# A change to a kernel

A Trainium2 kernel in raw Bass. Each change is traced through the code before it is run; then its result is given, and at the end why.

## The inputs

The reference program's inputs, by name, type and shape:

~~~text
L0_attn_a_x: float32 [4, 1024, 512]
L0_attn_a_Wqkv: float32 [512, 1536]
L0_attn_a_bqkv: float32 [1536]
L0_attn_a_Wo: float32 [512, 512]
L0_attn_a_bo: float32 [512]
L0_attn_b_W_in: float32 [5152, 512]
L0_attn_b_conv_w: float32 [4608, 1, 4]
L0_attn_b_conv_b: float32 [4608]
L0_attn_b_z_bias: float32 [512]
L0_attn_b_D: float32 [32]
L0_attn_b_W_out: float32 [512, 512]
L0_ffn_Wr: float32 [512, 8]
L0_ffn_br: float32 [8]
L0_ffn_Wd: float32 [8, 512, 16]
L0_ffn_bd: float32 [8, 16]
L0_ffn_Wu: float32 [8, 16, 512]
L0_ffn_bu: float32 [8, 512]
~~~

## The kernel

This version passes the check below. Parts that the changes do not touch are left out, as marked.

~~~python
from contextlib import ExitStack
import concourse.bass as bass
from concourse import mybir
F32 = mybir.dt.float32
F32R = mybir.dt.float32r
BF16 = mybir.dt.bfloat16
ALU = mybir.AluOpType
ACT = mybir.ActivationFunctionType
AX = mybir.AxisListType
P = 128
NB = 4
# ... lines 12 to 17 stand in the diff
GROUPS = HEADS * HS // P
SCALE = float(HS) ** -0.5
# ... lines 20 to 34 left out
E, R = 8, 16
ER = E * R
ZC = ER + E
BONUS = 3.0 * (1.0 - 1 / 1250)
NH, NS, HD = 32, 64, 16
PAIRS = NH // 2
CONV_TILES = (D + 2 * NH * NS) // P
Z_TILE = CONV_TILES
A_ROW = (CONV_TILES + KT) * P
TAPS = 4
NC = L // P
EPS = 1e-5
# ... lines 47 to 49 left out
        self.sem, self.per = sem, per
    def wait(self, eng, n, k):
        eng.wait_ge(self.sem, n * self.per + (k + 1))
class Chain:
    def __init__(self, eng, sem, per, n):
        self.eng, self.sem, self.per, self.n, self.k = eng, sem, per, n, 0
    def done(self, ins):
        self.k += 1
        ins.then_inc(self.sem, 1)
    def wait(self):
        self.eng.wait_ge(self.sem, self.n * self.per + self.k)
    def link(self, ins):
        self.done(ins)
        self.wait()
    def end(self):
        assert self.k == self.per, (self.sem, self.k, self.per)
def bc(ap, axis, n):
    a = ap.unsqueeze(axis)
    s = list(a.shape)
    s[axis] = n
    return a.broadcast_to(s)
def hybrid_layer(nc, x, Wqkv, bqkv, Wo, bo, W_in, conv_w, conv_b, z_bias, Dskip, W_out,
                 Wr, br, Wd, bd, Wu, bu, out):
    with ExitStack() as ctx:
        def sb(name, shape, dt=F32, at=ctx):
            return at.enter_context(nc.sbuf_tensor(name, shape, dt))
        def sem(name):
            return ctx.enter_context(nc.semaphore(name))
        def signal(name, per):
            return Signal(sem(name), per)
        qk_dram = nc.dram_tensor("qk_split", (GROUPS, P, 2 * 2 * KT * P), F32, kind="Internal").ap()
        v_dram = nc.dram_tensor("v_split", (P, 2 * KT * D), F32, kind="Internal").ap()
# ... lines 82 to 84 left out
        X = sb("X", [P, TT, D])
        uh = sb("uh", [P, KT, L], F32R)
        ul = sb("ul", [P, KT, L], F32R)
        wsh = sb("wsh", [P, KT, D])
        win = sb("win", [P, 2, 2, 2, KT, P], F32R)
        ident = sb("ident", [P, P])
# ... lines 91 to 94 left out
        after = sb("after", [P, P], F32R)
        onesr = sb("onesr", [P, P], F32R)
        ones = sb("ones", [P, P])
        before = sb("before", [P, E, E])
        halfs = sb("halfs", [P, TT])
        headof = sb("headof", [P, 2])
        bqk = sb("bqk", [P, 2 * GROUPS])
        bvb = sb("bvb", [P, D])
        bob = sb("bob", [P, D])
        bz = sb("bz", [P, ZC])
        conv = sb("conv", [P, CONV_TILES, TAPS + 1])
        zb = sb("zb", [P, KT])
        nzb = sb("nzb", [P, KT])
# ... lines 108 to 110 left out
        wu = sb("wu", [P, D])
        bu3 = sb("bu3", [3 * E, D], F32R)
        stats = sb("stats", [P, TT, 6])
        mv = sb("mv", [P, TT, 2])
        veps = sb("veps", [P, TT])
        rstd = sb("rstd", [P, TT])
        xh = sb("xh", [P, 2, D])
        ps = ctx.enter_context(nc.psum_tensor("ps", [P, 8, HB], F32))
# ... lines 119 to 129 left out
        s_pre_lo = sem("s_pre_lo")
        s_pre_tr = sem("s_pre_tr")
# ... lines 132 to 147 stand in the diff
        ln_lo = signal("ln_lo", TT)
        v_pe = signal("v_pe", TT)
        v_done = signal("v_done", TT)
        w_pe = signal("w_pe", TT)
        w_add = signal("w_add", TT)
        qkw_in = sem("qkw_in")
        pj = signal("pj", 4)
        pj_hi = signal("pj_hi", 4)
        pj_lo = signal("pj_lo", 4)
        vg_done = signal("vg_done", 1)
# ... lines 158 to 160 left out
        a_max = signal("a_max", 16)
# ... lines 162 to 166 left out
        o_copied = signal("o_copied", 2)
        o_rec = signal("o_rec", 2)
# ... lines 169 to 177 stand in the diff
        u_add = signal("u_add", TT)
        al_pe = signal("al_pe", TT)
        al_dve = signal("al_dve", TT)
        sp_act = signal("sp_act", 3)
        a_dve = signal("a_dve", 1)
        dc_pe = signal("dc_pe", 1)
        dc_act = signal("dc_act", 1)
        s_xz = [sem(f"s_xz{i}") for i in range(2)]
        xz_pe = signal("xz_pe", 8)
        xz_act = signal("xz_act", 8)
        xz_dve = signal("xz_dve", 8)
        xt_pe = signal("xt_pe", KT)
        xt_act = signal("xt_act", KT)
        s_bc = [sem(f"s_bc{i}") for i in range(2)]
        cp_pool = signal("cp_pool", 1)
# ... lines 193 to 195 left out
        ar_pool = signal("ar_pool", 1)
        cd_act = signal("cd_act", 1)
        xp_pool = signal("xp_pool", 1)
        seg_pool = signal("seg_pool", 4)
        sel_pool = signal("sel_pool", 4)
        st_pool = signal("st_pool", 1)
# ... lines 202 to 220 left out
        s_xzc = sem("s_xzc")
        s_bcc = [sem(f"s_bcc{w}") for w in range(2)]
# ... lines 223 to 235 stand in the diff
        def start(eng, name):
            for s in SIGNALS_OF[name]:
                eng.sem_inc(s.sem, 1)
        PHASES = 8
        def barrier(eng, b, k):
            eng.sem_inc(s_tick, 1)
            eng.drain().then_inc(s_bar, 1)
            eng.wait_ge(s_bar, b * (5 * PHASES) + 5 * (k + 2))
            eng.sem_inc(s_tick, 1)
# ... lines 245 to 248 left out
        with ExitStack() as c:
# ... lines 250 to 255 left out
            bul = sb("bul", [3 * E, D], F32R, at=c)
            rows = X[:, :, :].rearrange("p (a k) d -> p a k d", a=2)
            vw = win[:, :, :, :, :, :].rearrange("p a w s k n -> p (a w s k n)").rearrange("p (s k n) -> p s k n", s=2, k=KT)
            wot = wsh
# ... lines 260 to 268 stand in the diff
            PR = sb("PR", [P, 2, 2, HB], at=c)
            mneg = sb("mneg", [P, 2, TT], at=c)
# ... lines 271 to 273 left out
        with ExitStack() as c:
            zf = sb("zf", [P, TT, ZC], at=c)
            gmx = sb("gmx", [P, TT], at=c)
            ge_ = sb("ge_", [P, TT, E], at=c)
            gex = sb("gex", [P, TT, E], at=c)
            gsum = sb("gsum", [P, TT], at=c)
            gr = sb("gr", [P, TT], at=c)
            gates = sb("gates", [P, TT, E], at=c)
            gt = sb("gt", [P, TT, E, E], at=c)
            gq = sb("gq", [P, TT, E, E], at=c)
            gq2 = sb("gq2", [P, TT, E, E], at=c)
            rank = sb("rank", [P, TT, E], at=c)
            selg = sb("selg", [P, TT, E], at=c)
            wexp = sb("wexp", [P, TT, E], at=c)
            w3 = sb("w3", [P, TT, 3 * E], F32R, at=c)
            hg = sb("hg", [P, TT, ER], at=c)
            hgT = sb("hgT", [P, 2, P], at=c)
            w3T = sb("w3T", [3 * E, 2, P], F32R, at=c)
        with ExitStack() as c:
            xT = sb("xT", [P, KT, L], at=c)
            zs = sb("zs", [P, KT, L], at=c)
            Xtok = sb("Xtok", [P, NC, D], at=c)
# ... lines 296 to 299 left out
                a_raw = sb("a_raw", [P, NC, NH], at=c2)
                a_abs = sb("a_abs", [P, NC, NH], at=c2)
            BT = sb("BT", [P, NC, P], at=c)
            LM = sb("LM", [P, 4, HB], at=c)
# ... lines 304 to 317 left out
            ah = sb("ah", [P, NC, NH], F32R, at=c)
            al = sb("al", [P, NC, NH], F32R, at=c)
            dec = sb("dec", [P, NC, NH], at=c)
            etot = sb("etot", [P, NC, NH], at=c)
        etmp = LM[:, 0:2, :].rearrange("p a c -> p (a c)")
        etmp2 = LM[:, 2:4, :].rearrange("p a c -> p (a c)")
# ... lines 324 to 327 left out
        def _(sp):
# ... lines 329 to 363 left out
            for g in range(GROUPS):
                for w in range(2):
                    for s, src in enumerate((uh, ul)):
                        at = ((w * 2 + s) * KT) * P
                        sp.dma_start(qk_dram[g, :, at:at + KT * P].rearrange("p (k n) -> p k n", k=KT),
                                     src[:, :, w * D + g * P:w * D + (g + 1) * P].bitcast(F32)).then_inc(s_pre_st, 16)
            for s in range(2):
                sp.dma_start(v_dram[:, s * KT * D:(s + 1) * KT * D].rearrange("p (k n) -> p k n", k=KT),
                             vw[:, s].bitcast(F32)).then_inc(s_pre_st, 16)
            sp.wait_ge(s_pre_act, KT)
# ... lines 374 to 384 stand in the diff
                        j = 2 * hf + hh
                        for w, dst, order in ((0, QS[hf], (0, 1, 0)), (1, KS[hf], (0, 0, 1))):
                            for r, part in enumerate(order):
                                sp.dma_start(dst[r * HS:(r + 1) * HS, hh, :].bitcast(F32),
                                             EV[w][part][j * HS:(j + 1) * HS, :].bitcast(F32)).then_inc(s_stack[hf][hh], 16)
# ... lines 390 to 410 left out
                barrier(sp, b, 1)
                barrier(sp, b, 2)
# ... lines 413 to 419 stand in the diff
                def pair_weights(j, par):
                    for w in range(2):
                        sp.dma_start(win[:, par, w].bitcast(F32).rearrange("p s k n -> p (s k n)"),
                                     in_dram[bass.ds(j + (KT + w * PAIRS), 1)].rearrange("a p f -> p (a f)")).then_inc(s_bc[par], 16)
# ... lines 424 to 440 left out
                sp.wait_ge(s_ysave, b * (PAIRS * 64) + (PAIRS * 64 + 64))
# ... lines 442 to 451 stand in the diff
            pe.sem_inc(s_pre_pe, KT + 1)
# ... lines 453 to 470 left out
            for k in range(KT):
                t = pe.transpose(ps[:, 4, k * NH:(k + 1) * NH], arow[:, k * P:(k + 1) * P], ident[0:NH, 0:NH])
            t.then_inc(s_pre_tr, 1)
            first_barrier(pe)
            def three(dst, hi_l, lo_l, hi_r, lo_r, first, last):
# ... lines 476 to 514 stand in the diff
                        w_add.wait(pe, sig_in, t - 3)
                    for k in range(KT):
                        i = pe.matmul(ps[:, t % 4, :], src[:, k, t * P:(t + 1) * P], wsh[:, k, :],
# ... lines 518 to 534 stand in the diff
                    if ch == 0:
                        pe.wait_ge(qkw_in, (b * 4 + g) * 16 + 16)
                    else:
                        pj_lo.wait(pe, b * 4 + g, ch)
# ... lines 539 to 621 left out
                pe.wait_ge(s_wsh, b * 32 + 16)
                row_product(OT, b * 2, b)
# ... lines 624 to 648 stand in the diff
                        i = pe.transpose(ps[:, 4 + 2 * (t % 2) + c // 4, (c % 4) * P:(c % 4 + 1) * P],
                                         xT[:, t, c * P:(c + 1) * P], ident[:, :])
                    i.then_inc(xt_pe.sem, 1)
                for t in range(2 * KT):
                    pe.wait_ge(s_xz[t % 2], (b * 4 + (t // 2 + 1)) * 16)
                    if t >= 2:
                        xz_dve.wait(pe, b, t - 1)
                    for c in range(2):
                        for k in range(KT):
# ... lines 658 to 665 stand in the diff
                        pe.wait_ge(s_bc[par], occ * 32 + 32)
# ... lines 667 to 765 left out
        def _(act):
# ... lines 767 to 787 left out
            def turn(n):
                for t in range(TT):
                    ln_tp.wait(act, n, t + 1)
                    act.copy(uh[:, :, t * P:(t + 1) * P],
# ... lines 792 to 805 stand in the diff
                def project_hi(g, ch, first):
# ... lines 807 to 813 left out
                    act.activation(EV[w][0][:, c * HB:(c + 1) * HB], ps[:, 7, :], ACT.Identity,
                                   bias=bqk[:, w * GROUPS:w * GROUPS + 1] if first else
# ... lines 816 to 841 left out
                turn(b * 4 + 2)
                al_dve.wait(act, b, TT)
                act.activation(a_abs[:, :, :], a_raw[:, :, :], ACT.Abs).then_inc(sp_act.sem, 1)
                sp_act.wait(act, b, 1)
# ... lines 846 to 869 stand in the diff
                        cp_pool.wait(act, n, 1)
                    bc_pe.wait(act, n, w + 1)
                    act.activation((Bt, Ct)[w][:, par, :], wide(2 * w), ACT.Identity, scale=cpt[:, par, w, TAPS - 1:TAPS],
                                   bias=cpt[:, par, w, TAPS:TAPS + 1]).then_inc(bc_act.sem, 1)
# ... lines 874 to 914 left out
        def _(dve):
# ... lines 916 to 929 left out
            with dve.Fori(0, 5) as i_:
                for par in range(2):
                    n = i_ * 2 + par
                    for r in range(KT):
                        dve.wait_ge(s_pre_hi, n * KT + (r + 1))
                        dve.tensor_tensor(tiles[:, par, r, 1, :, :], ps[:, par * KT + r, :].rearrange("p (k n) -> p k n", k=KT),
                                          tiles[:, par, r, 0, :, :].bitcast(F32), ALU.subtract).then_inc(s_pre_lo, 1)
            dve.wait_ge(s_pre_small, 3 + KT)
# ... lines 938 to 1016 stand in the diff
                    cols = slice(c * HB, (c + 1) * HB)
                    pj_hi.wait(dve, b * 4 + g, ch + 1)
                    dve.scalar_tensor_tensor(EV[w][1][:, cols], ps[:, 7, :],
                                             bqk[:, w * GROUPS:w * GROUPS + 1] if first else bqk[:, bass.ds(g + w * GROUPS, 1)],
                                             EV[w][0][:, cols].bitcast(F32), ALU.add, ALU.subtract).then_inc(pj_lo.sem, 1)
# ... lines 1022 to 1041 left out
                for last in (False, True):
                    with (dve.Fori(0, GROUPS - 1) if not last else ExitStack()) as i_:
                        g = GROUPS - 1 if last else i_
                        for hf in range(2):
# ... lines 1046 to 1054 left out
                                if u in (8, 9):
                                    invert(p, hf, 0, u - 8, 2)
# ... lines 1057 to 1070 stand in the diff
                dve.tensor_tensor(a_f[:, :, :], a_raw[:, :, :], a_abs[:, :, :], ALU.subtract).then_inc(s_ma, 1)
                dve.wait_ge(s_ma, b * 3 + 2)
                dve.tensor_copy(ah[:, :, :], a_f[:, :, :]).then_inc(s_ma, 1)
                dve.wait_ge(s_ma, b * 3 + 3)
                dve.tensor_tensor(al[:, :, :], a_f[:, :, :], ah[:, :, :].bitcast(F32), ALU.subtract).then_inc(a_dve.sem, 1)
                def taps(dst, src, par_of, ticks, sig):
                    for k in range(1, TAPS):
                        i = dve.scalar_tensor_tensor(dst[:, k:L], src[:, 0:L - k], par_of(TAPS - 1 - k),
                                                     dst[:, k:L], ALU.mult, ALU.add)
# ... lines 1080 to 1095 stand in the diff
                def conv_pair(n, par, w):
                    ch = Chain(dve, s_bcc[w], 2, n)
                    bc_act.wait(dve, n, w + 1)
                    taps((Bt, Ct)[w][:, par, :], wide(2 * w), lambda k: cpt[:, par, w, k:k + 1], ch, bc_dve)
# ... lines 1100 to 1132 left out
                for m in range(KT):
                    dve.scalar_tensor_tensor(xT[:, m, :], xT[:, m, :], dsk[:, m:m + 1], yT[:, m, :], ALU.mult, ALU.add).then_inc(s_gate, 1)
# ... lines 1135 to 1143 stand in the diff
            start(pool, "gpsimd")
            pool.sem_inc(s_pre_free, 2)
            fills = [(ident, 0.0), (identb, 0.0), (mask_ts, 0.0), (mask_st, 0.0), (tri, 1.0), (ones, 1.0),
# ... lines 1147 to 1169 left out
            with pool.Fori(0, 5) as i:
                for par in range(2):
# ... lines 1172 to 1176 left out
                    pool.sem_inc(s_pre_free, 1)
            first_barrier(pool)
# ... lines 1179 to 1191 stand in the diff
                barrier(pool, b, 0)
                def values(g, hf):
                    at = g * P + hf * 64
                    pool.tensor_copy(VG[:, :, hf * 64:(hf + 1) * 64],
                                     V[:, :, at:at + 64] if isinstance(g, int) else V[:, :, bass.ds(at, 64)]
                                     ).then_inc(vg_done.sem, 1)
# ... lines 1198 to 1204 left out
                for last in (False, True):
                    with (pool.Fori(0, GROUPS - 1) if not last else ExitStack()) as i_:
                        g = GROUPS - 1 if last else i_
                        for hf in range(2):
                            p = b * 8 + g * 2 + hf
                            for c in range(2):
# ... lines 1211 to 1213 left out
                                pool.tensor_tensor(dst, OS[hf * 64:(hf + 1) * 64, :], rec[hf * 64:(hf + 1) * 64, :], ALU.mult).then_inc(o_scaled.sem, 1)
                                until(o_scaled, p, c + 1)
                            if not last:
# ... lines 1217 to 1226 stand in the diff
                pool.memset(etot[:, 0, :], 0.0)
                barrier(pool, b, 4)
# ... lines 1229 to 1269 left out
                for last in (False, True):
                    with (pool.Fori(0, PAIRS // 2 - 1) if not last else ExitStack()) as i_:
                        j2 = PAIRS // 2 - 1 if last else i_
                        for par in range(2):
                            j = j2 * 2 + par
                            n = b * PAIRS + j
                            if not (last and par):
                                if par or last:
                                    until(bc_dve, n, 0)
# ... lines 1279 to 1286 stand in the diff
        "L0_ffn_Wr", "L0_ffn_br", "L0_ffn_Wd", "L0_ffn_bd", "L0_ffn_Wu", "L0_ffn_bu"]
def kernel(**inputs):
# ... lines 1289 to 1302 left out
~~~

## The check

Each version is built for the chip and then run in the instruction-level simulator with its race detector on. The run must end, and the outputs must be finite and agree with the reference within bounds. A version can fail by a data race, a semaphore race, a deadlock, NaN or inf, wrong values, a read of memory that it has not written, or a refusal by the build. The simulator fills memory that was never written with NaN and refuses most reads of bytes that still belong to an earlier tile.

## Change 1, to the kernel above

~~~diff
--- before.py
+++ after.py
@@ -12,6 +12,7 @@
 L = 1024
 D = 512
 TT = L // P
+HALF = TT // 2
 KT = D // P
 HB = 512
 HEADS, HS = 16, 32
@@ -132,16 +133,16 @@
         s_pre_small = sem("s_pre_small")
         s_bar = sem("s_bar")
         s_tick = sem("s_tick")
-        s_x = sem("s_x")
-        s_out = sem("s_out")
-        s_dve = sem("s_dve")
-        s_dvp = sem("s_dvp")
-        s_dvf = sem("s_dvf")
+        s_x = [sem(f"s_x{t}") for t in range(TT)]
+        s_out = [sem(f"s_out{t}") for t in range(TT)]
+        s_stats = sem("s_stats")
+        s_aggr = sem("s_aggr")
+        s_gates = sem("s_gates")
         s_wbig = sem("s_wbig")
         s_wsh = sem("s_wsh")
         s_y = sem("s_y")
-        ln_var = signal("ln_var", 1)
-        ln_rstd = signal("ln_rstd", 1)
+        ln_var = signal("ln_var", 2)
+        ln_rstd = signal("ln_rstd", 2)
         ln_xh = signal("ln_xh", TT)
         ln_tp = signal("ln_tp", TT)
         ln_hi = signal("ln_hi", TT)
@@ -169,9 +170,9 @@
         o_scaled = signal("o_scaled", 2)
         z_pe = signal("z_pe", TT)
         z_dve = signal("z_dve", TT)
-        g_in = signal("g_in", 1)
-        g_exp = signal("g_exp", 1)
-        g_w = signal("g_w", 1)
+        g_in = signal("g_in", 2)
+        g_exp = signal("g_exp", 2)
+        g_w = signal("g_w", 2)
         t_pe = signal("t_pe", TT)
         t_act = signal("t_act", TT)
         u_pe = signal("u_pe", TT)
@@ -223,13 +224,14 @@
         s_gate = sem("s_gate")
         s_kone = sem("s_kone")
         s_bias = sem("s_bias")
+        s_ze = sem("s_ze")
         gate = signal("gate", KT)
         SIGNALS_OF = {
-            "vector": [ln_var, ln_xh, ln_lo, v_done, w_add, pj_lo, a_max, o_copied, o_rec, z_dve, g_in, g_w, u_add,
+            "vector": [ln_var, ln_lo, v_done, w_add, pj_lo, a_max, o_copied, o_rec, z_dve, g_in, g_w, u_add,
                        al_dve, a_dve, xz_dve, bc_dve, scan, m_dve, y_mid, y_dve, gate],
             "scalar": [ln_hi, pj_hi, m_act, ex, g_exp, t_act, sp_act, dc_act, xz_act, xt_act, bc_act,
                        bt_act, ed_act, ds_act, dt_act, seg_act, cd_act],
-            "gpsimd": [ln_rstd, vg_done, o_scaled, cp_pool, ar_pool, xp_pool, seg_pool, sel_pool, st_pool],
+            "gpsimd": [ln_rstd, ln_xh, vg_done, o_scaled, cp_pool, ar_pool, xp_pool, seg_pool, sel_pool, st_pool],
             "tensor": [ln_tp, v_pe, w_pe, pj, a_pe, m_pe, st_pe, pv, z_pe, t_pe, u_pe, al_pe, dc_pe,
                        xz_pe, xt_pe, bc_pe, bt_pe, ed_pe, ds_pe, dt_pe, seg_pe, g_pe, yb_pe, ya_pe],
         }
@@ -260,9 +262,9 @@
         with ExitStack() as c:
             V = sb("V", [P, TT, D], at=c)
             VG = sb("VG", [P, TT, P], at=c)
+            OT = sb("OT", [P, GROUPS, L], at=c)
             with ExitStack() as c2:
                 wv = sb("wv", [P, 2, KT, D], F32R, at=c2)
-            OT = sb("OT", [P, GROUPS, L], at=c)
             QS = [sb(f"QS{i}", [STACK + 1, 2, L], F32R, at=c) for i in range(2)]
             KS = [sb(f"KS{i}", [STACK + 1, 2, L], F32R, at=c) for i in range(2)]
             EV = [[sb(f"EV{w}{i}", [P, L], F32R, at=c) for i in range(2)] for w in range(2)]
@@ -374,11 +376,20 @@
             sp.dma_start(wout_dram, wot[:, :, :].rearrange("p k n -> p (k n)")).then_inc(s_pre_st, 16)
             sp.wait_ge(s_pre_st, 16 * 20)
             first_barrier(sp)
+            def first_weights():
+                sp.dma_start(wv[:, :, :, :].bitcast(F32), v_dram.rearrange("p (s k n) -> p s k n", s=2, k=KT)).then_inc(s_wbig, 16)
+                sp.dma_start(win[:, 0].bitcast(F32).rearrange("p w s k n -> p (w s k n)"), qk_dram[0]).then_inc(qkw_in, 16)
+                sp.dma_start(wsh[:, :, :], Wo.rearrange("(k p) n -> p k n", p=P)).then_inc(s_wsh, 16)
+            for t in range(TT):
+                sp.sem_inc(s_out[t], 16)
+            first_weights()
             with sp.Fori(0, NB) as b:
-                sp.dma_start(X[:, :, :], x[b].rearrange("(t p) d -> p t d", p=P)).then_inc(s_x, 16)
-                sp.dma_start(wv[:, :, :, :].bitcast(F32), v_dram.rearrange("p (s k n) -> p s k n", s=2, k=KT)).then_inc(s_wbig, 16)
-                sp.dma_start(wsh[:, :, :], Wo.rearrange("(k p) n -> p k n", p=P)).then_inc(s_wsh, 16)
-                sp.dma_start(win[:, 0].bitcast(F32).rearrange("p w s k n -> p (w s k n)"), qk_dram[0]).then_inc(qkw_in, 16)
+                for t in range(TT):
+                    sp.wait_ge(s_out[t], b * 16 + 16)
+                    sp.dma_start(X[:, t, :], x[b, t * P:(t + 1) * P, :] if isinstance(b, int) else
+                                 x[bass.ds(b, 1), t * P:(t + 1) * P, :].rearrange("a p d -> p (a d)")).then_inc(s_x[t], 16)
+                sp.wait_ge(s_bar, b * (5 * PHASES) + 5)
+                sp.sem_inc(s_tick, 1)
                 barrier(sp, b, 0)
                 def stack(g, hf):
                     for hh in range(2):
@@ -413,7 +424,7 @@
                 sp.dma_start(wsh[:, :, :].rearrange("p k n -> p (k n)"), wout_dram).then_inc(s_wsh, 16)
                 barrier(sp, b, 3)
                 for t in range(2 * KT):
-                    r = t if t < KT else Z_TILE + t - KT
+                    r = (Z_TILE if t % 2 else 0) + t // 2
                     if t >= 2:
                         xz_pe.wait(sp, b, t - 1)
                     sp.dma_start(win[:, t % 2, 0].bitcast(F32).rearrange("p s k n -> p (s k n)"), in_dram[r]).then_inc(s_xz[t % 2], 16)
@@ -442,10 +453,18 @@
                 barrier(sp, b, 5)
                 sp.dma_start(yT, y_dram.rearrange("(m p) t -> p m t", p=P)).then_inc(s_y, 16)
                 barrier(sp, b, 6)
-                barrier(sp, b, 7)
-                sp.dma_start(out[b].rearrange("(t p) d -> p t d", p=P), X[:, :, :]).then_inc(s_out, 16)
-                sp.wait_ge(s_out, b * 16 + 16)
+                first_weights()
                 sp.sem_inc(s_tick, 1)
+                sp.drain().then_inc(s_bar, 1)
+                for t in range(TT):
+                    u_add.wait(sp, b * 2 + 1, t + 1)
+                    sp.dma_start(out[bass.ds(b, 1), t * P:(t + 1) * P, :].rearrange("a p d -> p (a d)"), X[:, t, :]
+                                 ).then_inc(s_out[t], 16)
+            for t in range(TT):
+                sp.wait_ge(s_out[t], NB * 16 + 16)
+            sp.wait_ge(s_wbig, NB * 16 + 16)
+            sp.wait_ge(qkw_in, NB * 64 + 16)
+            sp.wait_ge(s_wsh, NB * 32 + 16)
         @block.tensor
         def _(pe):
             start(pe, "tensor")
@@ -476,39 +495,44 @@
                 pe.matmul(dst, hi_l, hi_r, start=first, stop=False)
                 pe.matmul(dst, hi_l, lo_r, start=False, stop=False)
                 return pe.matmul(dst, lo_l, hi_r, start=False, stop=last)
-            def turn(n):
-                for t in range(TT):
-                    ln_xh.wait(pe, n, t + 1)
-                    if t >= 2:
-                        ln_lo.wait(pe, n, t - 1)
-                    for k in range(KT):
-                        i = pe.transpose(ps[:, t % 2, k * P:(k + 1) * P], xh[:, t % 2, k * P:(k + 1) * P], ident[:, :])
-                    i.then_inc(ln_tp.sem, 1)
+            def turn(n, t):
+                ln_xh.wait(pe, n, t + 1)
+                if t >= 2:
+                    ln_lo.wait(pe, n, t - 1)
+                for k in range(KT):
+                    i = pe.transpose(ps[:, t % 2, k * P:(k + 1) * P], xh[:, t % 2, k * P:(k + 1) * P], ident[:, :])
+                i.then_inc(ln_tp.sem, 1)
+            def by_tile(n, product):
+                for t in range(TT + 1):
+                    if t < TT:
+                        turn(n, t)
+                    if t >= 1:
+                        ln_lo.wait(pe, n, t)
+                        product(t - 1, slice((t - 1) * P, t * P))
             def experts(n, f):
-                turn(n)
-                for t in range(TT):
-                    ln_lo.wait(pe, n, t + 1)
+                def logits(t, tok):
                     if t >= 2:
                         z_dve.wait(pe, f, t - 1)
                     for k in range(KT):
-                        tok = slice(t * P, (t + 1) * P)
                         i = three(ps[:, 2 + t % 2, 0:WIN], uh[:, k, tok], ul[:, k, tok],
                                   wdr[:, k, 0:WIN], wdr[:, k, ZC:ZC + WIN], k == 0, k == KT - 1)
                     i.then_inc(z_pe.sem, 1)
-                g_w.wait(pe, f, 1)
+                by_tile(n, logits)
                 for t in range(TT + 1):
                     if t < TT:
+                        if t % HALF == 0:
+                            g_w.wait(pe, f, t // HALF + 1)
                         if t >= 2:
                             t_act.wait(pe, f, t - 1)
-                        pe.transpose(ps[:, 4 + t % 2, 0:P], hg[:, t, :], ident[:, :])
-                        pe.transpose(ps[0:3 * E, 4 + t % 2, P:2 * P], w3[:, t, :].bitcast(F32), ident[:, :]).then_inc(t_pe.sem, 1)
+                        pe.transpose(ps[:, t % 2, 0:P], hg[:, t, :], ident[:, :])
+                        pe.transpose(ps[0:3 * E, t % 2, P:2 * P], w3[:, t, :].bitcast(F32), ident[:, :]).then_inc(t_pe.sem, 1)
                     if t >= 1:
                         q = t - 1
                         t_act.wait(pe, f, q + 1)
-                        if q >= 2:
-                            u_add.wait(pe, f, q - 1)
-                        pe.matmul(ps[:, 6 + q % 2, :], hgT[:, q % 2, :], wu[:, :], start=True, stop=False)
-                        pe.matmul(ps[:, 6 + q % 2, :], w3T[:, q % 2, :], bu3[:, :], start=False, stop=True).then_inc(u_pe.sem, 1)
+                        if q >= 4:
+                            u_add.wait(pe, f, q - 3)
+                        pe.matmul(ps[:, 4 + q % 4, :], hgT[:, q % 2, :], wu[:, :], start=True, stop=False)
+                        pe.matmul(ps[:, 4 + q % 4, :], w3T[:, q % 2, :], bu3[:, :], start=False, stop=True).then_inc(u_pe.sem, 1)
             def row_product(src, sig_in, b):
                 for t in range(TT):
                     if t >= 4:
@@ -518,17 +542,16 @@
                                       start=(k == 0), stop=(k == KT - 1))
                     i.then_inc(w_pe.sem, 1)
             with pe.Fori(0, NB) as b:
-                turn(b * 4)
-                pe.wait_ge(s_wbig, b * 16 + 16)
-                for t in range(TT):
-                    ln_lo.wait(pe, b * 4, t + 1)
+                def values(t, tok):
+                    if t == 0:
+                        pe.wait_ge(s_wbig, b * 16 + 16)
                     if t >= 2:
                         v_done.wait(pe, b, t - 1)
-                    tok = slice(t * P, (t + 1) * P)
                     for k in range(KT):
                         i = three(ps[:, 2 + t % 2, :], uh[:, k, tok], ul[:, k, tok], wv[:, 0, k, :], wv[:, 1, k, :],
                                   k == 0, k == KT - 1)
                     i.then_inc(v_pe.sem, 1)
+                by_tile(b * 4, values)
                 barrier(pe, b, 0)
                 def project(g, ch):
                     w, c = ch // 2, ch % 2
@@ -624,25 +647,24 @@
                 barrier(pe, b, 2)
                 experts(b * 4 + 1, b * 2)
                 barrier(pe, b, 3)
-                turn(b * 4 + 2)
-                for t in range(TT):
-                    ln_lo.wait(pe, b * 4 + 2, t + 1)
+                def decay_logits(t, tok):
                     if t >= 2:
                         al_dve.wait(pe, b, t - 1)
-                    tok = slice(t * P, (t + 1) * P)
                     for k in range(KT):
                         i = three(ps[:, 2 + t % 2, 0:WIN], uh[:, k, tok], ul[:, k, tok],
                                   waw[:, k, 0:WIN], waw[:, k, NH:NH + WIN], k == 0, k == KT - 1)
                     i.then_inc(al_pe.sem, 1)
-                a_dve.wait(pe, b, 1)
-                for bank, lhs in ((2, after), (3, onesr)):
-                    for part, src in enumerate((ah, al)):
-                        i = pe.matmul(ps[:, bank, 0:NC * NH], lhs[:, :], src[:, :, :].rearrange("p c h -> p (c h)"),
-                                      start=(part == 0), stop=(part == 1))
-                i.then_inc(dc_pe.sem, 1)
-                dc_act.wait(pe, b, 1)
+                by_tile(b * 4 + 2, decay_logits)
+                def decays():
+                    a_dve.wait(pe, b, 1)
+                    for bank, lhs in ((2, after), (3, onesr)):
+                        for part, src in enumerate((ah, al)):
+                            i = pe.matmul(ps[:, bank, 0:NC * NH], lhs[:, :], src[:, :, :].rearrange("p c h -> p (c h)"),
+                                          start=(part == 0), stop=(part == 1))
+                    i.then_inc(dc_pe.sem, 1)
+                    dc_act.wait(pe, b, 1)
                 def turn_x(t):
-                    xz_dve.wait(pe, b, t + 1)
+                    xz_dve.wait(pe, b, 2 * t + 1)
                     if t >= 2:
                         xt_act.wait(pe, b, t - 1)
                     for c in range(NC):
@@ -658,8 +680,10 @@
                             i = three(ps[:, 2 * (t % 2) + c, :], win[:, t % 2, 0, 0, k, :], win[:, t % 2, 0, 1, k, :],
                                       uh[:, k, c * HB:(c + 1) * HB], ul[:, k, c * HB:(c + 1) * HB], k == 0, k == KT - 1)
                     i.then_inc(xz_pe.sem, 1)
-                    if 1 <= t <= KT:
-                        turn_x(t - 1)
+                    if t == 0:
+                        decays()
+                    if t % 2:
+                        turn_x(t // 2)
                 barrier(pe, b, 4)
                 def project_half(n, occ, par, w, c, first=False):
                     if w == 0 and c == 0:
@@ -792,14 +816,15 @@
                              ps[:, t % 2, :].rearrange("p (k n) -> p k n", k=KT)).then_inc(ln_hi.sem, 1)
             def experts(n, f):
                 turn(n)
-                g_in.wait(act, f, 1)
-                act.activation(gex[:, :, :], ge_[:, :, :], ACT.Exp).then_inc(g_exp.sem, 1)
+                for h in range(2):
+                    g_in.wait(act, f, h + 1)
+                    act.activation(gex[:, h * HALF:(h + 1) * HALF, :], ge_[:, h * HALF:(h + 1) * HALF, :], ACT.Exp).then_inc(g_exp.sem, 1)
                 for t in range(TT):
                     t_pe.wait(act, f, t + 1)
                     if t >= 2:
                         u_pe.wait(act, f, t - 1)
-                    act.copy(hgT[:, t % 2, :], ps[:, 4 + t % 2, 0:P])
-                    act.copy(w3T[:, t % 2, :], ps[0:3 * E, 4 + t % 2, P:2 * P]).then_inc(t_act.sem, 1)
+                    act.copy(hgT[:, t % 2, :], ps[:, t % 2, 0:P])
+                    act.copy(w3T[:, t % 2, :], ps[0:3 * E, t % 2, P:2 * P]).then_inc(t_act.sem, 1)
             with act.Fori(0, NB) as b:
                 turn(b * 4)
                 barrier(act, b, 0)
@@ -846,24 +871,27 @@
                 act.activation(a_abs[:, :, :], a_abs[:, :, :], ACT.Exp, scale=-1.0).then_inc(sp_act.sem, 1)
                 sp_act.wait(act, b, 2)
                 act.activation(a_abs[:, :, :], a_abs[:, :, :], ACT.Ln, bias=1.0).then_inc(sp_act.sem, 1)
-                dc_pe.wait(act, b, 1)
-                act.activation(dec[:, :, :].rearrange("p c h -> p (c h)"), ps[:, 2, 0:NC * NH], ACT.Exp)
-                act.activation(etot[:, :, :].rearrange("p c h -> p (c h)"), ps[:, 3, 0:NC * NH], ACT.Exp).then_inc(dc_act.sem, 1)
                 def wide(bank):
                     return ps[:, bank:bank + 2, :].rearrange("p a c -> p (a c)")
                 for t in range(2 * KT):
+                    m = t // 2
                     xz_pe.wait(act, b, t + 1)
-                    if t < KT:
-                        act.activation(xT[:, t, :], wide(2 * (t % 2)), ACT.Identity, scale=conv[:, t, TAPS - 1:TAPS],
-                                       bias=conv[:, t, TAPS:TAPS + 1]).then_inc(xz_act.sem, 1)
+                    if t % 2 == 0:
+                        act.activation(xT[:, m, :], wide(0), ACT.Identity, scale=conv[:, m, TAPS - 1:TAPS],
+                                       bias=conv[:, m, TAPS:TAPS + 1]).then_inc(xz_act.sem, 1)
                     else:
-                        xz_dve.wait(act, b, t)
-                        act.activation(etmp, wide(2 * (t % 2)), ACT.Exp, scale=-1.0,
-                                       bias=nzb[:, t - KT:t - KT + 1]).then_inc(xz_act.sem, 1)
-                    if 1 <= t <= KT:
-                        xt_pe.wait(act, b, t)
-                        act.copy(Xtok[:, :, (t - 1) * P:t * P],
-                                 wide(4 + 2 * ((t - 1) % 2)).rearrange("p (c n) -> p c n", c=NC)).then_inc(xt_act.sem, 1)
+                        if t >= 3:
+                            xz_dve.wait(act, b, t - 1)
+                        act.activation(etmp, wide(2), ACT.Exp, scale=-1.0, bias=nzb[:, m:m + 1]).then_inc(s_ze, 1)
+                        act.wait_ge(s_ze, b * KT + (m + 1))
+                        act.activation(etmp, etmp, ACT.Identity, bias=1.0).then_inc(xz_act.sem, 1)
+                        xt_pe.wait(act, b, m + 1)
+                        act.copy(Xtok[:, :, m * P:(m + 1) * P],
+                                 wide(4 + 2 * (m % 2)).rearrange("p (c n) -> p c n", c=NC)).then_inc(xt_act.sem, 1)
+                    if t == 0:
+                        dc_pe.wait(act, b, 1)
+                        act.activation(dec[:, :, :].rearrange("p c h -> p (c h)"), ps[:, 2, 0:NC * NH], ACT.Exp)
+                        act.activation(etot[:, :, :].rearrange("p c h -> p (c h)"), ps[:, 3, 0:NC * NH], ACT.Exp).then_inc(dc_act.sem, 1)
                 barrier(act, b, 4)
                 def tap(n, par, w):
                     if w == 0:
@@ -938,79 +966,87 @@
             dve.tensor_tensor(waw[:, :, NH:2 * NH], ps[:, 4, 0:KT * NH].rearrange("p (k n) -> p k n", k=KT),
                               waw[:, :, 0:NH].bitcast(F32), ALU.subtract)
             first_barrier(dve)
-            def normalize(n):
+            def tile_stats(n, t):
+                dve.bn_stats(stats[:, t, :], X[:, t, :]).then_inc(s_stats, 1)
+                if t % HALF == HALF - 1:
+                    h = t // HALF
+                    dve.wait_ge(s_stats, n * TT + (t + 1))
+                    dve.sem_inc(s_tick, 1)
+                    for q in range(h * HALF, (h + 1) * HALF):
+                        i = dve.bn_aggr(mv[:, q, :], stats[:, q, :])
+                    i.then_inc(s_aggr, 1)
+                    dve.wait_ge(s_aggr, n * 2 + (h + 1))
+                    dve.tensor_scalar(veps[:, h * HALF:(h + 1) * HALF],
+                                      mv[:, h * HALF:(h + 1) * HALF, 1:2].rearrange("p t o -> p (t o)"),
+                                      EPS, None, ALU.add).then_inc(ln_var.sem, 1)
+            def lo(n, t):
+                ln_hi.wait(dve, n, t + 1)
+                tok = slice(t * P, (t + 1) * P)
+                dve.tensor_tensor(ul[:, :, tok], ps[:, t % 2, :].rearrange("p (k n) -> p k n", k=KT),
+                                  uh[:, :, tok].bitcast(F32), ALU.subtract).then_inc(ln_lo.sem, 1)
+            def add_tiles(n, product, added, bank, stats_of):
                 for t in range(TT):
-                    i = dve.bn_stats(stats[:, t, :], X[:, t, :])
-                ch = Chain(dve, s_dve, 2, n)
-                ch.link(i)
-                dve.sem_inc(s_tick, 1)
+                    product.wait(dve, n, t + 1)
+                    dve.tensor_tensor(X[:, t, :], ps[:, bank + t % 4, :], X[:, t, :], ALU.add).then_inc(added.sem, 1)
+                    if stats_of is not None and t >= 1:
+                        added.wait(dve, n, t)
+                        tile_stats(stats_of, t - 1)
+                if stats_of is not None:
+                    added.wait(dve, n, TT)
+                    tile_stats(stats_of, TT - 1)
+            def experts(n, f, stats_of):
+                ch = Chain(dve, s_gates, 26, f)
+                def logits(t):
+                    z_pe.wait(dve, f, t + 1)
+                    dve.tensor_tensor(zf[:, t, :], ps[:, 2 + t % 2, 0:ZC], bz[:, :], ALU.add).then_inc(z_dve.sem, 1)
+                def gate_weights(h):
+                    ts = slice(h * HALF, (h + 1) * HALF)
+                    z_dve.wait(dve, f, (h + 1) * HALF)
+                    lg = zf[:, ts, ER:ZC]
+                    ch.link(dve.tensor_reduce(gmx[:, ts], lg, AX.X, ALU.max))
+                    dve.tensor_tensor(ge_[:, ts, :], lg, bc(gmx[:, ts], 2, E), ALU.subtract).then_inc(g_in.sem, 1)
+                    g_exp.wait(dve, f, h + 1)
+                    ch.link(dve.tensor_reduce(gsum[:, ts], gex[:, ts, :], AX.X, ALU.add))
+                    ch.link(dve.reciprocal(gr[:, ts], gsum[:, ts]))
+                    ch.link(dve.tensor_tensor(gates[:, ts, :], gex[:, ts, :], bc(gr[:, ts], 2, E), ALU.mult))
+                    ch.link(dve.tensor_tensor(gt[:, ts, :, :], bc(gates[:, ts, :], 2, E), bc(gates[:, ts, :], 3, E), ALU.subtract))
+                    ch.link(dve.scalar_tensor_tensor(gq[:, ts, :, :], gt[:, ts, :, :], 0.0, bc(before[:, :, :], 1, HALF), ALU.is_ge, ALU.mult))
+                    ch.link(dve.scalar_tensor_tensor(gq2[:, ts, :, :], gt[:, ts, :, :], 0.0, gq[:, ts, :, :], ALU.is_gt, ALU.max))
+                    ch.link(dve.tensor_reduce(rank[:, ts, :], gq2[:, ts, :, :], AX.X, ALU.add))
+                    ch.link(dve.scalar_tensor_tensor(selg[:, ts, :], rank[:, ts, :], 2.0, gates[:, ts, :], ALU.is_lt, ALU.mult))
+                    ch.link(dve.tensor_reduce(gsum[:, ts], selg[:, ts, :], AX.X, ALU.add))
+                    ch.link(dve.reciprocal(gr[:, ts], gsum[:, ts]))
+                    ch.link(dve.tensor_tensor(wexp[:, ts, :], selg[:, ts, :], bc(gr[:, ts], 2, E), ALU.mult))
+                    dve.tensor_copy(w3[:, ts, 2 * E:3 * E], wexp[:, ts, :])
+                    ch.link(dve.tensor_copy(w3[:, ts, 0:E], wexp[:, ts, :]))
+                    dve.tensor_tensor(w3[:, ts, E:2 * E], wexp[:, ts, :], w3[:, ts, 0:E].bitcast(F32), ALU.subtract)
+                    for t in range(h * HALF, (h + 1) * HALF):
+                        i = dve.scalar_tensor_tensor(hg[:, t, :].rearrange("p (e r) -> p e r", e=E),
+                                                     zf[:, t, 0:ER].rearrange("p (e r) -> p e r", e=E), 0.0,
+                                                     bc(wexp[:, t, :], 2, R), ALU.max, ALU.mult)
+                    i.then_inc(g_w.sem, 1)
                 for t in range(TT):
-                    i = dve.bn_aggr(mv[:, t, :], stats[:, t, :])
-                ch.link(i)
-                dve.tensor_scalar(veps[:, :], mv[:, :, 1:2].rearrange("p t o -> p (t o)"), EPS, None, ALU.add).then_inc(ln_var.sem, 1)
-                ln_rstd.wait(dve, n, 1)
-                def lo(t):
-                    ln_hi.wait(dve, n, t + 1)
-                    tok = slice(t * P, (t + 1) * P)
-                    dve.tensor_tensor(ul[:, :, tok], ps[:, t % 2, :].rearrange("p (k n) -> p k n", k=KT),
-                                      uh[:, :, tok].bitcast(F32), ALU.subtract).then_inc(ln_lo.sem, 1)
-                for t in range(TT):
-                    if t >= 2:
-                        ln_tp.wait(dve, n, t - 1)
-                    dve.tensor_scalar(xh[:, t % 2, :], X[:, t, :], mv[:, t, 0:1], rstd[:, t:t + 1],
-                                      ALU.subtract, ALU.mult).then_inc(ln_xh.sem, 1)
-                    if t >= 1:
-                        lo(t - 1)
-                lo(TT - 1)
-            def add_rows(n):
-                for t in range(TT):
-                    w_pe.wait(dve, n, t + 1)
-                    dve.tensor_tensor(X[:, t, :], ps[:, t % 4, :], X[:, t, :], ALU.add).then_inc(w_add.sem, 1)
-            def experts(n, f):
-                normalize(n)
-                ch = Chain(dve, s_dvf, 14, f)
-                for t in range(TT):
-                    z_pe.wait(dve, f, t + 1)
-                    i = dve.tensor_tensor(zf[:, t, :], ps[:, 2 + t % 2, 0:ZC], bz[:, :], ALU.add)
-                    i.then_inc(z_dve.sem, 1)
-                z_dve.wait(dve, f, TT)
-                lg = zf[:, :, ER:ZC]
-                ch.link(dve.tensor_reduce(gmx[:, :], lg, AX.X, ALU.max))
-                dve.tensor_tensor(ge_[:, :, :], lg, bc(gmx[:, :], 2, E), ALU.subtract).then_inc(g_in.sem, 1)
-                g_exp.wait(dve, f, 1)
-                ch.link(dve.tensor_reduce(gsum[:, :], gex[:, :, :], AX.X, ALU.add))
-                ch.link(dve.reciprocal(gr[:, :], gsum[:, :]))
-                ch.link(dve.tensor_tensor(gates[:, :, :], gex[:, :, :], bc(gr[:, :], 2, E), ALU.mult))
-                gj, gi = bc(gates[:, :, :], 2, E), bc(gates[:, :, :], 3, E)
-                ch.link(dve.tensor_tensor(gt[:, :, :, :], gj, gi, ALU.is_gt))
-                ch.link(dve.tensor_tensor(gq[:, :, :, :], gj, gi, ALU.is_ge))
-                ch.link(dve.tensor_tensor(gq2[:, :, :, :], gq[:, :, :, :], bc(before[:, :, :], 1, TT), ALU.mult))
-                ch.link(dve.tensor_tensor(gq[:, :, :, :], gq2[:, :, :, :], gt[:, :, :, :], ALU.max))
-                ch.link(dve.tensor_reduce(rank[:, :, :], gq[:, :, :, :], AX.X, ALU.add))
-                ch.link(dve.scalar_tensor_tensor(selg[:, :, :], rank[:, :, :], 2.0, gates[:, :, :], ALU.is_lt, ALU.mult))
-                ch.link(dve.tensor_reduce(gsum[:, :], selg[:, :, :], AX.X, ALU.add))
-                ch.link(dve.reciprocal(gr[:, :], gsum[:, :]))
-                ch.link(dve.tensor_tensor(wexp[:, :, :], selg[:, :, :], bc(gr[:, :], 2, E), ALU.mult))
-                dve.tensor_copy(w3[:, :, 2 * E:3 * E], wexp[:, :, :])
-                ch.link(dve.tensor_copy(w3[:, :, 0:E], wexp[:, :, :]))
-                dve.tensor_tensor(w3[:, :, E:2 * E], wexp[:, :, :], w3[:, :, 0:E].bitcast(F32), ALU.subtract)
-                for t in range(TT):
-                    i = dve.scalar_tensor_tensor(hg[:, t, :].rearrange("p (e r) -> p e r", e=E),
-                                                 zf[:, t, 0:ER].rearrange("p (e r) -> p e r", e=E), 0.0,
-                                                 bc(wexp[:, t, :], 2, R), ALU.max, ALU.mult)
-                i.then_inc(g_w.sem, 1)
-                for t in range(TT):
-                    u_pe.wait(dve, f, t + 1)
-                    dve.tensor_tensor(X[:, t, :], ps[:, 6 + t % 2, :], X[:, t, :], ALU.add).then_inc(u_add.sem, 1)
+                    lo(n, t)
+                    if 1 <= t < TT - 1:
+                        logits(t - 1)
+                gate_weights(0)
+                logits(TT - 2)
+                logits(TT - 1)
+                gate_weights(1)
                 ch.end()
+                add_tiles(f, u_pe, u_add, 4, stats_of)
             def wide(bank):
                 return ps[:, bank:bank + 2, :].rearrange("p a c -> p (a c)")
             with dve.Fori(0, NB) as b:
-                dve.wait_ge(s_x, b * 16 + 16)
-                normalize(b * 4)
                 for t in range(TT):
-                    v_pe.wait(dve, b, t + 1)
-                    dve.tensor_tensor(V[:, t, :], ps[:, 2 + t % 2, :], bvb[:, :], ALU.add).then_inc(v_done.sem, 1)
+                    dve.wait_ge(s_x[t], b * 16 + 16)
+                    tile_stats(b * 4, t)
+                for t in range(TT + 1):
+                    if t < TT:
+                        lo(b * 4, t)
+                    if t >= 1:
+                        v_pe.wait(dve, b, t)
+                        dve.tensor_tensor(V[:, t - 1, :], ps[:, 2 + (t - 1) % 2, :], bvb[:, :], ALU.add).then_inc(v_done.sem, 1)
                 barrier(dve, b, 0)
                 def project_lo(g, ch, first):
                     w, c = ch // 2, ch % 2
@@ -1057,14 +1093,16 @@
                             take(p, 1)
                             invert(p, hf, 1, 0, 1)
                 barrier(dve, b, 1)
-                add_rows(b * 2)
+                add_tiles(b * 2, w_pe, w_add, 0, b * 4 + 1)
                 barrier(dve, b, 2)
-                experts(b * 4 + 1, b * 2)
+                experts(b * 4 + 1, b * 2, b * 4 + 2)
                 barrier(dve, b, 3)
-                normalize(b * 4 + 2)
-                for t in range(TT):
-                    al_pe.wait(dve, b, t + 1)
-                    dve.tensor_copy(a_raw[:, t, :], ps[:, 2 + t % 2, 0:NH]).then_inc(al_dve.sem, 1)
+                for t in range(TT + 1):
+                    if t < TT:
+                        lo(b * 4 + 2, t)
+                    if t >= 1:
+                        al_pe.wait(dve, b, t)
+                        dve.tensor_copy(a_raw[:, t - 1, :], ps[:, 2 + (t - 1) % 2, 0:NH]).then_inc(al_dve.sem, 1)
                 sp_act.wait(dve, b, 3)
                 dve.tensor_scalar(a_raw[:, :, :], a_raw[:, :, :], 0.0, -1.0, ALU.max, ALU.mult).then_inc(s_ma, 1)
                 dve.wait_ge(s_ma, b * 3 + 1)
@@ -1080,16 +1118,15 @@
                         if k < TAPS - 1:
                             ticks.link(i)
                     i.then_inc(sig.sem, 1)
-                ch = Chain(dve, s_xzc, 16, b)
+                ch = Chain(dve, s_xzc, 12, b)
                 for t in range(2 * KT):
+                    m = t // 2
                     xz_act.wait(dve, b, t + 1)
-                    if t < KT:
-                        taps(xT[:, t, :], wide(2 * (t % 2)), lambda k: conv[:, t, k:k + 1], ch, xz_dve)
+                    if t % 2 == 0:
+                        taps(xT[:, m, :], wide(0), lambda k: conv[:, m, k:k + 1], ch, xz_dve)
                     else:
-                        m = t - KT
-                        ch.link(dve.tensor_scalar(etmp2, etmp, 1.0, None, ALU.add))
-                        ch.link(dve.reciprocal(etmp2, etmp2))
-                        dve.scalar_tensor_tensor(zs[:, m, :], wide(2 * (t % 2)), zb[:, m:m + 1], etmp2,
+                        ch.link(dve.reciprocal(etmp2, etmp))
+                        dve.scalar_tensor_tensor(zs[:, m, :], wide(2), zb[:, m:m + 1], etmp2,
                                                  ALU.add, ALU.mult).then_inc(xz_dve.sem, 1)
                 ch.end()
                 barrier(dve, b, 4)
@@ -1135,9 +1172,9 @@
                 for m in range(KT):
                     dve.wait_ge(s_gate, b * KT + (m + 1))
                     dve.tensor_tensor(zs[:, m, :], xT[:, m, :], zs[:, m, :], ALU.mult).then_inc(gate.sem, 1)
-                add_rows(b * 2 + 1)
+                add_tiles(b * 2 + 1, w_pe, w_add, 0, b * 4 + 3)
                 barrier(dve, b, 6)
-                experts(b * 4 + 3, b * 2 + 1)
+                experts(b * 4 + 3, b * 2 + 1, None)
                 barrier(dve, b, 7)
         @block.gpsimd
         def _(pool):
@@ -1179,13 +1216,29 @@
             def until(sig, n, k):
                 sig.wait(pool, n, k)
                 pool.sem_inc(s_tick, 1)
-            def inverse_root(n):
-                ln_var.wait(pool, n, 1)
-                pool.tensor_tensor(rstd[:, :], veps[:, :], halfs[:, :], ALU.pow).then_inc(ln_rstd.sem, 1)
+            def inverse_root(n, h):
+                until(ln_var, n, h + 1)
+                hs = slice(h * HALF, (h + 1) * HALF)
+                pool.tensor_tensor(rstd[:, hs], veps[:, hs], halfs[:, hs], ALU.pow).then_inc(ln_rstd.sem, 1)
+                until(ln_rstd, n, h + 1)
+            def center(n, t):
+                if t >= 2:
+                    until(ln_tp, n, t - 1)
+                pool.tensor_scalar(xh[:, t % 2, :], X[:, t, :], mv[:, t, 0:1], rstd[:, t:t + 1],
+                                   ALU.subtract, ALU.mult).then_inc(ln_xh.sem, 1)
+            def first_tiles(n):
+                inverse_root(n, 0)
+                for t in range(2):
+                    center(n, t)
+            def other_tiles(n):
+                for t in range(2, TT):
+                    if t == HALF:
+                        inverse_root(n, 1)
+                    center(n, t)
             with pool.Fori(0, NB) as b:
-                inverse_root(b * 4)
-                pool.wait_ge(ln_rstd.sem, b * 4 + 2)
-                pool.sem_inc(s_tick, 1)
+                first_tiles(b * 4)
+                other_tiles(b * 4)
+                until(ln_xh, b * 4, TT)
                 for i in range(2):
                     pool.memset(KS[i][STACK:STACK + 1, :, :].bitcast(F32), 1.0).then_inc(s_kone, 1)
                 pool.wait_ge(s_kone, b * 2 + 2)
@@ -1217,10 +1270,12 @@
                                 values(g + 1, hf)
                                 until(vg_done, p + 2, 1)
                 barrier(pool, b, 1)
+                first_tiles(b * 4 + 1)
                 barrier(pool, b, 2)
-                inverse_root(b * 4 + 1)
+                other_tiles(b * 4 + 1)
+                first_tiles(b * 4 + 2)
                 barrier(pool, b, 3)
-                inverse_root(b * 4 + 2)
+                other_tiles(b * 4 + 2)
                 pool.memset(XP[:, :, :, :, :], 0.0)
                 pool.memset(SB_[:, :, :, :], 0.0)
                 until(dc_act, b, 1)
@@ -1279,8 +1334,9 @@
                                 taps_of(n + 1, j + 1, 1 - par)
                             mix(n, j, par)
                 barrier(pool, b, 5)
+                first_tiles(b * 4 + 3)
                 barrier(pool, b, 6)
-                inverse_root(b * 4 + 3)
+                other_tiles(b * 4 + 3)
                 barrier(pool, b, 7)
 _INS = ["L0_attn_a_x", "L0_attn_a_Wqkv", "L0_attn_a_bqkv", "L0_attn_a_Wo", "L0_attn_a_bo", "L0_attn_b_W_in",
         "L0_attn_b_conv_w", "L0_attn_b_conv_b", "L0_attn_b_z_bias", "L0_attn_b_D", "L0_attn_b_W_out",
~~~

### Trace

1. Hunks, in order.
- `HALF` = 4.
- `s_x`, `s_out` per tile; new `s_stats`, `s_aggr`, `s_gates`, `s_ze`; `ln_var`, `ln_rstd`, `g_in`, `g_exp`, `g_w` get `per` 2.
- `ln_xh` start tick moves to gpsimd.
- `OT` is allocated before the `wv` scope.
- SP: `first_weights` before the loop and after barrier 6; per-tile load and store; barrier 7 split; x/z row order interleaved.
- PE: `by_tile`; expert transposes to banks 0/1, up-product to banks 4..7; `decays` at t = 0 of the xz loop.
- ACT: `gex` by halves; new bank numbers; `etmp + 1` moves to ACT.
- DVE: `tile_stats`, `lo`, `add_tiles`, `gate_weights(h)`; chains of 26 and 12.
- Pool: `center` writes `xh` from `X`, `mv`, `rstd`.

2. Counts. `Signal.wait` waits for `n*per + k + 1`; `start` gives the extra 1.
- `s_gates`: links in `gate_weights` are gmx, gsum, gr, gates, gt, gq, gq2, rank, selg, gsum, gr, wexp, w3 = 13; two halves give 26.
- `s_xzc`: `taps` links k = 1, 2, so 2 × 4 + 4 reciprocals = 12.
- `s_bar`: SP still adds 8 per trip. Its wait `b*40 + 5` at b = 1 is 45, the value of `barrier(.., 0, 7)`: 5 × 9 = 45.
- `qkw_in` 16 + 64 per trip, `s_wsh` 16 + 32 per trip, `s_wbig` 16 + 16 per trip agree with the final waits.
- `tile_stats` runs for n = 4b, 4b+1, 4b+2, 4b+3 in that order, so `s_stats`, `s_aggr`, `ln_var` line up.

3. X between trips. The store of tile t waits `u_add` t+1 of f = 2b+1. The load waits `s_out[t]` ≥ 16b+16: 16 from `sem_inc` at b = 0, 32 after the first store. DVE reads after `s_x[t]`; Pool's `center` follows `ln_var`. Pool's reads for n = 4b+3 precede `ln_xh` → `ln_tp` → `u_pe` → the add. Ordered.

4. Do stats, `mv`, `rstd` get overwritten under Pool? In `add_tiles`, the half-0 `mv` of the next n is written after `u_pe` 5 (`w_pe` 5 where the next n is 4b+1 or 4b+3). That follows PE's `turn(n, 7)`, which waited `ln_xh` 8, so all centers of n are complete. `first_tiles(n+1)` writes `xh` slots 0, 1 after `ln_var`, later than the same point; PE's last transposes completed before its `u_pe` increments, as the Trainium skill, "PSUM — Partial Sum Buffer", says matmuls complete in program order. `center` is an SBUF-only `tensor_scalar`, so Pool's lack of PSUM access is no obstacle; `until(ln_rstd, ..)` covers the same-engine read of `rstd`.

5. `first_weights` after barrier 6. `wv` now lies past `OT`, over `QS`/`KS`/`EV`. `OT` is written in attention, so the move separates it from `wv`. In the experts scope the tensors per partition: `zf` 4352, `gt`/`gq`/`gq2` 6144, `hg` 4096, `hgT` 1024, `w3` 768, `w3T` 1024, small ones under 2000: about 19.3 KB. `V` is 16384 bytes, `VG` 4096, `OT` 4 × 1024 × 4 = 16384, so `wv` starts 36864 bytes into the scope and clears the experts tensors. The mamba tensors `xT`, `zs`, `Xtok` cover it; their last printed use (the `gate` product, the W_out product) is before barrier 6. Before the loop, `first_barrier` orders it. `KS` memset in trip b comes after `until(ln_xh, b*4, TT)` but before barrier 0. Does it overlap `wv` while PE's `values` still reads it? `wv` is 2 × 4 × 512 × 4 = 16384 bytes. `QS[0]`, `QS[1]` are 2 × 1024 × 4 = 8192 each, so they fill exactly `wv`'s range and `KS` starts at 53248, just beyond. Stack DMAs into `QS` come after barrier 0. Where the `QS` extra row is written is left out.

6. Experts banks. Transposes into banks 0/1 at t = 0, 1 wait `g_w` 1. DVE issues `gate_weights(0)` after `lo(n, 7)`, and PE waited `ln_lo` 8 in `by_tile` before `logits(7)`, so banks 0/1 are free. Deadlock? PE `logits(7)` waits `z_dve` 6 (tiles 0..5, done in DVE's loop); `logits(6)` waits 5. ACT's `turn(n)` ends before `g_in` 1. DVE `gate_weights(0)`, `gate_weights(1)` need ACT's exp, whose h = 1 precedes the copy loop; `logits(6)`, `logits(7)` need PE's `z_pe` 7 and 8. No cycle. Banks 4..7: q ≥ 4 waits `u_add` q−3, the add of tile q−4. ACT's `ps[:, 0/1]` copies against PE: `t_act` t−1.

7. Gate algebra. `gt = gj − gi`; `gq = (gt ≥ 0) × before`; `gq2 = max(gt > 0, gq)`: the old rank. The operand `bc(before, 1, HALF)` is [P, 4, 8, 8] with a stride-0 dim, now fed to `scalar_tensor_tensor`. The only printed passing uses of that instruction have at most two free dims. `gq`/`gt` slices are contiguous; `before` merges to two dims (0×4, 1×64) if the builder merges. The Trainium skill does not say how many dims this instruction takes; the builder's check is unseen, so this stays an open risk.

8. xz loop, b = 0. t = 0: PE writes banks 0/1, then `decays` waits `a_dve`, writes 2/3, waits `dc_act`. ACT does xT(0), then `dec`, `etot`. DVE reaches `a_dve` before its xz loop; ACT's `sp_act` 3 precedes its loop. Banks 0/1 at t = 0 follow `ln_lo` 8; banks 2/3 follow `a_dve`, after the `a_raw` copies. t = 1: PE writes 2/3 after `dc_act`, `turn_x(0)` waits `xz_dve` 1 (taps of xT 0). t ≥ 2 waits `xz_dve` t−1.

9. Bank collisions and `etmp`. ACT reads `wide(2)` then DVE after `xz_act`; distinct times. ACT at t = 3 waits `xz_dve` 2, DVE's t = 1, which read `etmp`. The in-place add waits `s_ze`. DVE's `etmp2` write at t = 3 follows its read at t = 1 with linked taps between. ACT at t = 1 waits `xt_pe` 1, which PE gives after `xz_dve` 1. `turn_x(3)` waits `xz_dve` 7, `xt_act` 2. `a_raw`/`a_abs` scope versus `LM`: `LM` follows `BT` (4096 bytes), the pair is 2048 bytes, so no overlap.

10. Pool's `memset(etot[:, 0, :])` follows `until(dc_act, b, 1)`. Its `XP`, `SB_` memsets now follow `other_tiles`, after barrier 3 as before. Early `first_tiles(4b+2)` touches only persistent tensors. DVE's trip b+1 stats follow barrier 7.

11. Semaphore races. `s_out[t]` gets `sem_inc` then `wait_ge` on SP itself. `qkw_in`'s next load is issued after barrier 6, after all PE waits of trip b. Semaphore count grows by about 15. `s_bar` at 45: SP cannot add barrier 0 of the next trip before waiting 45.

12. Weighing. No printed line shows a certain fault. Open risks: the 4-D `scalar_tensor_tensor` (refusal), and unseen tensors under `wv`. The riskiest new access is the early `wv` load, closed by `barrier(sp, b, 6)`. The forecast leans to a pass, with a build refusal next.

Verdict before the run: it passes the check (chance of passing: 57 in 100).

### Result

The version passed the check.

## Why change 1 passed

A near version failed with a data race:

~~~text
RaceCondition: Serialization hazard (Pool instruction with Q7 core 6 writing SBUF partitions 96-111 then Pool instruction with Q7 core 0 writing SBUF partitions 96-111): the earlier instruction is Pool instruction #49 and engine Pool is only synchronized with Pool instructions through #47 when the current instruction issues; two Q7 cores both reading, or both writing, the same 16 SBUF partitions at the same time can corrupt data and hang the Pool engine (seen on trn2 hardware). Make the Pool engine wait for the earlier instruction's completion before it issues the current one.
Earlier instruction:
[cut]
~~~

From that version to this one:

~~~diff
--- before.py
+++ after.py
@@ -1239,4 +1239,5 @@
                 first_tiles(b * 4)
                 other_tiles(b * 4)
+                until(ln_xh, b * 4, TT)
                 for i in range(2):
                     pool.memset(KS[i][STACK:STACK + 1, :, :].bitcast(F32), 1.0).then_inc(s_kone, 1)
~~~

The tightest place is Pool's queue at the start of each trip. The change moved the centering to Pool: `center` writes `xh[:, t % 2, :]` from start partition 0 over all 128 partitions, so Q7 core 6 writes partitions 96-111. The next Pool instruction is `pool.memset(KS[i][STACK:STACK + 1, :, :]..., 1.0)`. Cores are counted from the operand's start partition, so core 0 writes this row; the message's partitions fit `STACK` = 96 (3 × `HS` = 3 × 32), though the line defining `STACK` is left out.

The deciding rule comes from the message: two Q7 cores must not write the same 16 partitions at once, even in different tensors. The Trainium skill, "GPSIMD Engine Reference", adds that a core starts the next Pool instruction once its own share is done, so program order is no barrier.

In the near version nothing stood between `other_tiles(b * 4)` and the memset. The pair is likely the last `center` (t = 7) and the first `KS` memset; the message names only #49 and #47. `until(ln_xh, b * 4, TT)` waits for all eight `center` completions and closes it. In the kernel before the change, `pool.wait_ge(ln_rstd.sem, b * 4 + 2)` did this job behind the `rstd` write.

On a chip. No chip run of this version is shown, and a pass in the simulator leaves that open.

The trace in hindsight. The pass was forecast without the real risk. Step 5 quoted `until(ln_xh, b*4, TT)` only to place the memset against `wv`, never as the wait separating two Q7 cores; step 12 named the `wv` load as riskiest instead.

Step 11's count holds: seven more each for `s_x` and `s_out`, plus `s_ze`, is 15. Step 5 is false in two places by its own stacked offsets, which put `wv` at bytes 36864 to 53248. It says `wv` lies over `QS`/`KS`/`EV`, but only the two `QS` share that range. It says `xT`, `zs`, `Xtok` cover `wv`, but `xT` and `zs` end at 32768 and `Xtok` at 49152, so the last 4096 bytes lie under later tensors of that scope.

The pass settles step 7's four-dimensional `scalar_tensor_tensor` (built) and unseen tensors under `wv`, in the simulator only. Steps 5 and 9 rested on an assumed stacked allocation and left-out tensors.

To carry over. When a change puts a new full-width write on Pool, look at the Pool instructions after it: if one writes from another start partition, such as a single-row memset, check that a wait or an explicit drain makes Pool wait for the earlier instruction's completion first, even when the tensors differ.
